# A change to a kernel

A Trainium2 kernel in raw Bass. Each change is traced through the code before it is run; then its result is given, and at the end why.

## The inputs

From the reference program:

~~~python
kernel_name = 'mk_adaln_d2_jaxref_r8_5f5e69'
~~~

The reference program's inputs, by name, type and shape:

~~~text
L0_attn_X: float32 [32, 256, 128]
L0_attn_W_q: float32 [128, 128]
L0_attn_W_k: float32 [128, 128]
L0_attn_W_v: float32 [128, 128]
L0_attn_b_q: float32 [128]
L0_attn_b_k: float32 [128]
L0_attn_b_v: float32 [128]
L0_ffn_w_gate: float32 [352, 128]
L0_ffn_w_up: float32 [352, 128]
L0_ffn_w_down: float32 [128, 352]
L0_c: float32 [32, 128]
L0_wmod: float32 [128, 768]
L1_attn_qkv_kernel: float32 [128, 384]
L1_attn_qkv_bias: float32 [1, 384]
L1_ffn_gate_w: float32 [8, 128]
L1_ffn_w1: float32 [8, 128, 704]
L1_ffn_w2: float32 [8, 704, 128]
L1_ffn_w3: float32 [8, 128, 704]
L1_c: float32 [32, 128]
L1_wmod: float32 [128, 768]
~~~

## The kernel

This version passes the check below. Parts that the changes do not touch are left out, as marked.

~~~python
from contextlib import ExitStack
import concourse.bass as bass
from concourse import mybir
F32 = mybir.dt.float32
F32R = mybir.dt.float32r
BF16 = mybir.dt.bfloat16
I32 = mybir.dt.int32
ACT = mybir.ActivationFunctionType
ALU = mybir.AluOpType
AX = mybir.AxisListType.X
P = 128
NB = 32
S = 256
PAIRS = NB // 2
TOK = 2 * S
TILES = TOK // P
QB = 16
FI = 352
FCH = ((0, 128), (128, 128), (256, 96))
NH = 16
HD = 8
NHP = 2 * NH
ROWS = 3 * HD
EXP = 4
MH = 704
FULL = MH // P
TAIL = MH - FULL * P
PAIRCH = 2 * FULL + 1
CHUNKS = EXP // 2 * PAIRCH
TAILCH = FULL
NEG = -1.0e30
SCALE0 = float(P) ** -0.5
SCALE1 = float(2 * P) ** -0.5
EPS = 1e-5
GRID = 1.5 * 2.0 ** 22
EXPONENT = 0x7F800000
BELOW_ONE = 1.0 - 2.0 ** -23
SMALL = 15
DVE_STEPS = 48
def front_plan():
    uses = [("T1", "A"), ("Q", "A"), ("K", "A"), ("V", "D")]
    uses += [("S0", "A"), ("S1", "A"), ("PT0", "A"), ("PT1", "A"), ("O", "D")]
    uses += [("T2", "A")]
    for t in range(TILES):
        uses += [(f"G{t}", "D"), (f"U{t}", "D"), ]
    uses += [(f"HT{t}", "A") for t in range(TILES)]
    uses += [("T3", "A"), ("LQ", "D"), ("LK", "D"), ("LV", "A")]
    for g in range(NHP // 4):
        uses += [(f"SA{g}", "D"), (f"SB{g}", "D"), (f"SC{g}", "D")]
    uses += [("MT", "D"), ("VT0", "A"), ("VT1", "A")]
    for g in range(NHP // 4):
        uses += [(f"TA{g}", "A"), (f"TB{g}", "A"), (f"TC{g}", "A")]
        if g % 2 and g > 1:
            uses += [(f"OT{(g - 3) // 2}", "D")]
    uses += [(f"OT{NHP // 8 - 1}", "D"), ("AT", "A"), ("T4", "A"), ("LG", "D")]
    return uses
USES = front_plan()
POS = {name: n for n, (name, _) in enumerate(USES)}
OWNER = dict(USES)
ORDER = {name: sum(1 for _, w in USES[:n] if w == who) + 1 for n, (name, who) in enumerate(USES)}
FREES = {who: sum(1 for _, w in USES if w == who) for who in "AD"}
assert len(USES) % 3 == 0
BESIDE = {"norm1": (0,), "root1": (1,), "scores": (2,), "norm2": (3,), "root2": (4,), "quantise_x": (5, 6, 7),
          "quantise_h": (8, 9, 10, 11, 12), "norm3": (13,), "root3": (14,), "stacking": (15, 16),
          "maxima": (17,), "rows": (18, 19), "root4": (20,), "routing": (21,)}
assert [ch for chunks in BESIDE.values() for ch in chunks] == list(range(CHUNKS))
class Turn:
    def __init__(self, reg, plus):
        self.reg, self.plus = reg, plus
    def scaled(self, n, plus=0):
        plus += self.plus * n
        return plus if self.reg is None else self.reg * n + plus
class Signal:
    def __init__(self, sem, n, step=1, credit=False):
        self.sem, self.n, self.step, self.credit = sem, n, step, n if credit else 0
        self.sent = 0
    def at(self, it, k):
        assert 1 <= k <= self.n
        return it.scaled(self.n * self.step, (self.credit + k) * self.step)
    def before(self, it, k):
        assert self.credit and 1 <= k <= self.n
        return it.scaled(self.n * self.step, k * self.step)
def adaln_two_blocks(nc, X, Wq, Wk, Wv, bq, bk, bv, w_gate, w_up, w_down, c0, wmod0,
                     qkv_w, qkv_b, gate_w, w1, w2, w3, c1, wmod1, out):
    with ExitStack() as ctx:
        def sb(name, shape, dt=F32):
            return ctx.enter_context(nc.sbuf_tensor(name, shape, dt))
        def bank(name):
            return ctx.enter_context(nc.psum_tensor(name, [P, 512], F32))
        def sem(name):
            return ctx.enter_context(nc.semaphore(name))
        def signal(name, n, step=1, credit=False):
            return Signal(sem(name), n, step, credit)
        front = [bank(f"front{i}") for i in range(3)]
        accum = bank("accum")
        gate_ps = [bank("gate_ps0"), bank("gate_ps1")]
        up_ps = bank("up_ps")
        y_ps = bank("y_ps")
        def fb(name):
            return front[POS[name] % 3]
        wg_hi, wg_lo = sb("wg_hi", [P, CHUNKS, P], F32R), sb("wg_lo", [P, CHUNKS, P], F32R)
        wu_hi, wu_lo = sb("wu_hi", [P, CHUNKS, P], F32R), sb("wu_lo", [P, CHUNKS, P], F32R)
        wd = sb("wd", [P, CHUNKS, P])
        q_stack = sb("q_stack", [P, NH, S], F32R)
        k_stack = sb("k_stack", [P, NH, S], F32R)
        arena = sb("arena", [P, 6144])
        def part(at, *shape):
            n = 1
            for x in shape:
                n *= x
            v = arena[:, at:at + n]
            if len(shape) == 2:
                v = v.rearrange("p (a b) -> p a b", a=shape[0])
            if len(shape) == 3:
                v = v.rearrange("p (a b c) -> p a b c", a=shape[0], b=shape[1])
            return v
        h1t, q0t, k0t = part(0, TOK), part(512, TOK), part(1024, TOK)
        v0 = part(1536, TILES, P)
        p0 = part(2048, TILES, S)
        p0t = part(3072, 2, 2 * S)
        hid = part(0, TILES * FI)
        qw1, qw2 = part(1408, TILES * FI), part(2816, TILES * FI)
        tanh0 = part(4224, 2, FI)
        hidt = part(4928, 2, 3 * P)
        h3t, v32 = part(0, TOK), part(512, TOK)
        probs = part(1024, 6, 512)
        o_t = part(0, 2, 512)
        att = part(4096, HD, 2 * NHP)
        att_rows = part(4608, HD, P)
        att_nat = part(5632, TILES, P)
        stage = [part(0, CHUNKS, P), part(3072, CHUNKS, P)]
        qk_vals = sb("qk_vals", [P, 4 * TOK])
        q_hi, q_lo, k_hi, k_lo = [qk_vals[:, TOK * i:TOK * (i + 1)].bitcast(F32R) for i in range(4)]
        vals = qk_vals[:].rearrange("p (n e) -> p n e", e=32)
        m_hi, m_lo = sb("m_hi", [NH, TOK], F32R), sb("m_lo", [NH, TOK], F32R)
        x_in = sb("x_in", [P, TILES, P])
        xr = sb("xr", [P, TILES, P])
        xh = sb("xh", [P, TILES, P])
        tmp = sb("tmp", [P, TILES, P])
        bc = sb("bc", [P, 2, 5 * P])
        gate_rows = sb("gate_rows", [P, 2, P])
# ... lines 142 to 159 left out
        ident_b = sb("ident_b", [P, P], BF16)
        mask_q, mask_k = sb("mask_q", [P, P], BF16), sb("mask_k", [P, P], BF16)
        one_zeros = sb("one_zeros", [P, 32 - HD])
        st6 = sb("st6", [P, TILES, 6])
        mv = sb("mv", [P, TILES, 2])
# ... lines 165 to 167 left out
        qam, qsc, qiv = sb("qam", [P, 88]), sb("qsc", [P, 88]), sb("qiv", [P, 88])
        mneg = sb("mneg", [P, 2 * NHP])
        rden = sb("rden", [P, 2 * NHP])
        lg, ex = sb("lg", [P, TILES, EXP]), sb("ex", [P, TILES, EXP])
# ... lines 172 to 178 left out
        mod_rows = nc.dram_tensor("mod_rows", [NB, 6 * P], F32).ap()
# ... lines 180 to 197 left out
        front_ready = signal("front_ready", len(USES))
        act_front = signal("act_front", FREES["A"], credit=True)
        dve_front = signal("dve_front", FREES["D"], credit=True)
        smax_ready = signal("smax_ready", 2)
        tanh0_ready = signal("tanh0_ready", TILES)
        accum_ready = signal("accum_ready", 5)
        accum_free = signal("accum_free", 5, credit=True)
# ... lines 205 to 226 left out
        def send(ins, s):
            s.sent += 1
            ins.then_inc(s.sem, s.step)
        def turns(eng, front, experts_alone):
            front(Turn(None, 0), None)
            with eng.Fori(0, PAIRS - 1) as it:
                front(Turn(it, 1), Turn(it, 0))
            experts_alone(Turn(None, PAIRS - 1))
        def credits(eng, *which):
            for s in which:
                eng.sem_inc(s.sem, s.n * s.step)
# ... lines 238 to 240 left out
        def maxima():
            return fb("MT")[0:NH, :].rearrange("c (t b r) -> c b t r", t=8, b=2)
        def by_batch(x):
            return x.rearrange("c (b t r) -> c b t r", b=2, t=8)
        def flat(stack):
            return stack[:].rearrange("p c s -> p (c s)").rearrange("p (n r) -> p r n", r=NHP)
        def stack_cols(stack, rows, h, half):
            b, r = h // NH, 2 * (h % NH) + half
            return flat(stack)[32 * b:32 * b + rows, r, :]
        def stack_both(stack, rows, h):
            b, r = h // NH, 2 * (h % NH)
            return flat(stack)[32 * b:32 * b + rows, r:r + 2, :]
# ... lines 253 to 259 left out
        def full_chunks(e):
            first = PAIRCH * (e // 2) + (FULL + 1) * (e % 2)
            return slice(first, first + FULL)
        def tail_chunk(e):
            return PAIRCH * (e // 2) + TAILCH
        def last_chunk(e):
            return tail_chunk(e) if e % 2 == 0 else PAIRCH * (e // 2 + 1) - 1
        block = ctx.enter_context(nc.Block())
        @block.sync
        def _(sp):
# ... lines 270 to 289 left out
            def columns(dst, w, e, loaded):
                full, tail, at = full_chunks(e), tail_chunk(e), TAIL * (e % 2)
                sp.dma_start(dst[:, full, :], w[e][:, 0:FULL * P].rearrange("d (k f) -> d k f", f=P)).then_inc(loaded, 16)
                sp.dma_start(dst[:, tail, at:at + TAIL], w[e][:, FULL * P:MH]).then_inc(loaded, 16)
# ... lines 294 to 305 left out
            def front_turn(it, _):
# ... lines 307 to 309 left out
                for stack, hi, lo, use, rows in ((q_stack, q_hi, q_lo, "LQ", "hhl"), (k_stack, k_hi, k_lo, "LK", "hlh")):
                    sp.wait_ge(dve_front.sem, dve_front.at(it, ORDER[use]))
                    for n, which in enumerate(rows):
                        src = hi if which == "h" else lo
                        for b in range(2):
                            at = 32 * b + HD * n
                            send(sp.dma_start(stack[at:at + HD, :, :].bitcast(F32), src[:, S * b:S * (b + 1)].bitcast(F32)), stacked)
                sp.wait_ge(act_front.sem, act_front.at(it, ORDER["LV"]))
                for b in range(2):
                    stack = (q_stack, k_stack)[b]
                    send(sp.dma_start(stack[64:64 + HD, :, :].bitcast(F32), v32[:, S * b:S * (b + 1)]), v_stacked)
                sp.wait_ge(dve_front.sem, dve_front.at(it, ORDER["MT"]))
                for n, src in enumerate((m_hi, m_lo)):
                    for b in range(2):
                        at = 32 * b + ROWS + n
                        send(sp.dma_start(q_stack[at:at + 1, :, :].bitcast(F32),
                                          src[:, S * b:S * (b + 1)].bitcast(F32)), m_stacked)
                sp.wait_ge(act_front.sem, act_front.at(it, ORDER["AT"]))
                for t in range(TILES):
                    send(sp.dma_start(att_nat[:, t, :],
# ... lines 330 to 335 left out
        def _(pool):
# ... lines 337 to 347 left out
            g.memset(one_zeros[:, 0:1], 1.0)
            g.memset(one_zeros[:, 1:32 - HD], 0.0).then_inc(s_pool, 1)
            g.memset(k_stack[0:64].bitcast(F32), 1.0).then_inc(s_pool, 1)
            pool.wait_ge(s_pool, 9)
            def front_turn(it, _):
                def root(n):
                    pool.wait_ge(var_ready.sem, var_ready.at(it, n))
                    send(g.tensor_tensor(rstd[:], ve[:], mhalf[:], ALU.pow), rstd_ready)
                root(1)
                root(2)
                root(3)
                pool.wait_ge(stacked.sem, stacked.at(it, 12))
                width = [P, 2 * NHP, 32 - HD]
                send(g.tensor_tensor(vals[:, :, HD:32], one_zeros[:].unsqueeze(1).to_broadcast(width),
                                     one_zeros[:, 1:2].unsqueeze(1).to_broadcast(width), ALU.add), vals_cleared)
                root(4)
            turns(pool, front_turn, lambda m: None)
        @block.scalar
        def _(act):
            a = nc.scalar.activation
            act.wait_ge(s_ld, 16 * SMALL)
            a(res[0:NB, 0:2, :], x_in[0:NB, 0:2, :], ACT.Tanh, scale=0.5).then_inc(s_act0, 1)
            act.wait_ge(s_ct, 1)
            a(sct, y_ps[:, 0:2 * NB], ACT.Copy).then_inc(s_sct, 1)
# ... lines 372 to 376 left out
            credits(act, act_front, stored)
            def modulated(dst, ps, scale, bias):
                for b in range(2):
                    last = a(dst[:, b], ps[:, b], ACT.Identity, scale=mp[:, scale, b:b + 1], bias=mp[:, bias, b:b + 1])
                return last
            def halves(x):
                return x.rearrange("p (b s) -> p b s", b=2)
            def experts(m, chunks):
                def tanh(ch):
                    act.wait_ge(g_ready.sem, g_ready.at(m, ch + 1))
                    if ch >= 2:
                        act.wait_ge(h_ready.sem, h_ready.at(m, ch - 1))
                    send(a(tt[:, ch % 2, :], gate_ps[ch % 2][:], ACT.Tanh, scale=0.5), tanh_ready)
                for ch in chunks:
                    if ch == 0:
                        tanh(0)
                    if ch + 1 < CHUNKS:
                        tanh(ch + 1)
            def experts_end(m):
                act.wait_ge(res_ready.sem, res_ready.at(m, 1))
                send(act.dma_start(o_v[bass.ds(m.scaled(1), 1)].rearrange("o t k d -> (o t) k d"), res[:]), stored)
            def front_turn(it, m):
                def beside(*stages):
                    for stage_ in stages:
                        if m:
                            experts(m, BESIDE[stage_])
                def arrives(use):
                    act.wait_ge(front_ready.sem, front_ready.at(it, POS[use] + 1))
                beside("norm1", "root1")
                act.wait_ge(mp_ready.sem, mp_ready.at(it, 1))
# ... lines 407 to 412 left out
                for b in range(2):
                    act.wait_ge(smax_ready.sem, smax_ready.at(it, b + 1))
                    for h in range(2):
                        t = 2 * b + h
                        last = a(p0[:, t, :], fb(f"S{b}")[:, S * h:S * (h + 1)], ACT.Exp, scale=SCALE0,
                                 bias=smax[:, t:t + 1], accum_out=rsum[:, t:t + 1])
                    send(last, act_front)
                for b in range(2):
                    arrives(f"PT{b}")
                    send(a(p0t[:, b, :], fb(f"PT{b}")[:], ACT.Copy), act_front)
                beside("norm2", "root2", "quantise_x")
                arrives("T2")
                send(a(xqt, fb("T2")[:], ACT.Copy), act_front)
                for t in range(TILES):
                    arrives(f"G{t}")
                    send(a(tanh0[:, t % 2, :], fb(f"G{t}")[:, 0:FI], ACT.Tanh, scale=0.5), tanh0_ready)
                beside("quantise_h")
                for t in range(TILES):
                    arrives(f"HT{t}")
                    a(hidt[:, t % 2, 0:2 * P], fb(f"HT{t}")[:, 0:2 * P], ACT.Copy)
                    n = FCH[2][1]
                    send(a(hidt[0:n, t % 2, 2 * P:3 * P], fb(f"HT{t}")[0:n, 2 * P:3 * P], ACT.Copy), act_front)
                beside("norm3", "root3")
                arrives("T3")
                send(modulated(h3t.rearrange("p (b t r) -> p b r t", b=2, t=8),
                               fb("T3")[:].rearrange("p (b r t) -> p b r t", b=2, t=8), 7, 6), act_front)
                for use, dst, col in (("LQ", q_hi, 2), ("LK", k_hi, 3)):
                    arrives(use)
                    send(a(dst, fb(use)[:], ACT.Identity, bias=cols[:, col:col + 1]), act_hi)
                arrives("LV")
                send(a(v32, fb("LV")[:], ACT.Identity, bias=cols[:, 4:5]), act_front)
                beside("stacking")
                arrives("MT")
                send(a(by_batch(m_hi[:]), maxima(), ACT.Copy), act_hi)
                act.wait_ge(vals_cleared.sem, vals_cleared.at(it, 1))
                for b in range(2):
                    arrives(f"VT{b}")
                    send(a(vals[:, NHP * b:NHP * (b + 1), 0:HD], fb(f"VT{b}")[:, 0:NHP * HD].rearrange("p (r e) -> p r e", e=HD), ACT.Copy), act_front)
                beside("maxima")
                def weighted_out(n):
                    act.wait_ge(accum_ready.sem, accum_ready.at(it, 2 + n))
                    if n >= 2:
                        arrives(f"OT{n - 2}")
                    send(a(o_t[:, n % 2, :], accum[:], ACT.Copy), accum_free)
                for g in range(NHP // 4):
                    for n, kind in enumerate("ABC"):
                        arrives(f"T{kind}{g}")
                        send(a(probs[:, 3 * (g % 2) + n, :], fb(f"T{kind}{g}")[:], ACT.Exp, scale=SCALE1), act_front)
                    if g % 2 == 0 and g:
                        weighted_out(g // 2 - 1)
                weighted_out(NHP // 8 - 1)
                arrives("AT")
                rows = att_rows[0:2 * NHP].rearrange("r t (c e o) -> r e o c t", e=HD // 2, o=2)
                for o in range(2):
                    last = a(rows[:, :, o], fb("AT")[2 * NHP * o:2 * NHP * (o + 1), :]
                             .rearrange("r (e c t) -> r e c t", e=HD // 2, t=8), ACT.Copy)
                send(last, act_front)
                beside("rows", "root4")
                arrives("T4")
                send(modulated(halves(h4[:]), halves(fb("T4")[:]), 10, 9), act_front)
                act.wait_ge(logit_ready.sem, logit_ready.at(it, 1))
                send(a(ex[:], lg[:], ACT.Exp), ex_ready)
                beside("routing")
                act.wait_ge(act_front.sem, act_front.at(it, ORDER["T4"]))
                if m:
                    act.wait_ge(u_ready.sem, u_ready.at(m, CHUNKS))
# ... lines 479 to 481 left out
            def experts_alone(m):
                experts(m, range(CHUNKS))
                experts_end(m)
# ... lines 485 to 487 left out
        def _(dve):
            v = nc.vector
            before = [0]
            def step0(ins):
                before[0] += 1
                ins.then_inc(s_pre, 1)
                dve.wait_ge(s_pre, before[0])
            def quantise(step, src, dst, w1_, w2_, n, between=lambda k: None):
                def blocks(x):
                    return x.rearrange("p (n q) -> p n q", q=QB)
                def per_block(x):
                    return x[:, 0:n].unsqueeze(2).to_broadcast([P, n, QB])
                a1, a2 = w1_[:, 0:n * QB], w2_[:, 0:n * QB]
                step(v.tensor_reduce(qam[:, 0:n], blocks(src), AX, ALU.max, apply_absolute_value=True))
                step(v.tensor_scalar(qsc[:, 0:n], qam[:, 0:n], 1.0 / 6.0, 1e-12, ALU.mult, ALU.max))
                step(v.reciprocal(qam[:, 0:n], qsc[:, 0:n]))
                step(v.tensor_scalar(qiv[:, 0:n], qam[:, 0:n], BELOW_ONE, None, ALU.mult))
# ... lines 505 to 515 left out
            def split(src, hi, lo):
                step0(v.tensor_copy(hi, src))
                return v.tensor_tensor(lo, src, hi.bitcast(F32), ALU.subtract)
            def clamp(g, dst, w1_, w2_):
                v.tensor_scalar(w1_, g, 0.0, 2.0, ALU.is_ge, ALU.mult)
                step0(v.tensor_copy(w2_, g))
                step0(v.scalar_tensor_tensor(w2_, w2_, -1.0, w2_, ALU.mult, ALU.max))
                step0(v.tensor_scalar(w2_, w2_, 0.25, None, ALU.max))
                step0(v.scalar_tensor_tensor(dst, w1_, -1.0, w2_, ALU.add, ALU.mult))
# ... lines 525 to 568 left out
            def rows_of(j):
                return bc[:, :, P * j:P * (j + 1)].unsqueeze(2).to_broadcast([P, 2, 2, P])
            def tiles(x):
                return x.rearrange("p (b h) d -> p b h d", b=2)
            def mix(m, e):
                dve.wait_ge(down_done.sem, down_done.at(m, last_chunk(e) + 1))
                for t in range(TILES):
                    y = y_ps[:, P * t:P * (t + 1)]
                    if e == 0:
                        last = v.tensor_scalar(mixed[:, t, :], y, cw[:, t, e:e + 1], None, ALU.mult)
                    else:
                        last = v.scalar_tensor_tensor(mixed[:, t, :], y, cw[:, t, e:e + 1], mixed[:, t, :], ALU.mult, ALU.add)
                send(last, y_free)
            def experts(m, chunks):
                for ch in chunks:
                    dve.wait_ge(tanh_ready.sem, tanh_ready.at(m, ch + 1))
                    send(v.scalar_tensor_tensor(tt[:, ch % 2, :], tt[:, ch % 2, :], 1.0, gate_ps[ch % 2][:], ALU.add, ALU.mult), g_free)
                    for e in range(EXP - 1):
                        if ch == last_chunk(e) + 2:
                            mix(m, e)
                    dve.wait_ge(u_ready.sem, u_ready.at(m, ch + 1))
                    if ch >= 2:
                        dve.wait_ge(down_done.sem, down_done.at(m, ch - 1))
                    dve.wait_ge(g_free.sem, g_free.at(m, ch + 1))
                    send(v.tensor_tensor(h32[:, ch % 3], tt[:, ch % 2, :], up_ps[:], ALU.mult), h_ready)
            def experts_end(m):
                mix(m, EXP - 1)
                dve.wait_ge(y_free.sem, y_free.at(m, EXP))
                dve.wait_ge(gate_rows_loaded.sem, gate_rows_loaded.at(m, 1))
                send(v.tensor_tensor(tiles(mixed[:]), tiles(mixed[:]),
                                     gate_rows[:].unsqueeze(2).to_broadcast([P, 2, 2, P]), ALU.mult), gated)
                dve.wait_ge(gated.sem, gated.at(m, 1))
                send(v.tensor_tensor(res[:], res[:], mixed[:], ALU.add), res_ready)
            def experts_alone(m):
                experts(m, range(CHUNKS))
                experts_end(m)
            def front_turn(it, m):
                def beside(stage_):
                    if m:
                        experts(m, BESIDE[stage_])
                def between(stage_):
                    def chunk(k):
                        if m:
                            experts(m, BESIDE[stage_][k:k + 1])
                    return chunk
                def step(ins):
                    send(ins, dve_step)
                    dve.wait_ge(dve_step.sem, dve_step.at(it, (dve_step.sent - 1) % DVE_STEPS + 1))
                def arrives(use):
                    dve.wait_ge(front_ready.sem, front_ready.at(it, POS[use] + 1))
                def own(s, k):
                    dve.wait_ge(s.sem, s.at(it, k))
# ... lines 621 to 643 left out
                for b in range(2):
                    arrives(f"S{b}")
                    step(v.tensor_reduce(smax[:, 2 * b:2 * b + 2], fb(f"S{b}")[:].rearrange("p (h k) -> p h k", h=2),
                                         AX, ALU.max, negate=True))
                    send(v.tensor_scalar(smax[:, 2 * b:2 * b + 2], smax[:, 2 * b:2 * b + 2], SCALE0, None, ALU.mult), smax_ready)
                arrives("O")
                step(v.reciprocal(rinv[:], rsum[:]))
                own(bc_loaded, 1)
                for t in range(TILES):
                    last = v.scalar_tensor_tensor(xr[:, t, :], fb("O")[:, P * t:P * (t + 1)], rinv[:, t:t + 1],
                                                  bc[:, t // 2, 0:P], ALU.mult, ALU.mult)
                send(last, dve_front)
                own(dve_front, ORDER["O"])
                step(v.tensor_tensor(xr[:], xr[:], x_in[:], ALU.add))
                beside("norm2")
                normalise(2, xr)
                own(xh_ready, 2)
                step(v.tensor_tensor(tiles(tmp[:]), tiles(xh[:]), rows_of(2), ALU.mult))
                step(v.tensor_tensor(tiles(tmp[:]), tiles(tmp[:]), rows_of(1), ALU.add))
                send(quantise(step, tmp[:].rearrange("p t d -> p (t d)"), xh[:].rearrange("p t d -> p (t d)"),
                              qw1, qw2, TOK // QB, between("quantise_x")), xq_ready)
                for t in range(TILES):
                    own(tanh0_ready, t + 1)
                    send(v.scalar_tensor_tensor(tanh0[:, t % 2, :], tanh0[:, t % 2, :], 1.0, fb(f"G{t}")[:, 0:FI],
                                                ALU.add, ALU.mult), dve_front)
                    arrives(f"U{t}")
                    own(dve_front, ORDER[f"G{t}"])
                    send(v.scalar_tensor_tensor(hid[:, FI * t:FI * (t + 1)], tanh0[:, t % 2, :], 0.5, fb(f"U{t}")[:, 0:FI],
                                                ALU.mult, ALU.mult), dve_front)
                own(dve_front, ORDER["U3"])
                send(quantise(step, hid, hid, qw1, qw2, TILES * FI // QB, between("quantise_h")), hq_ready)
                own(accum_ready, 1)
                send(v.tensor_tensor(tiles(tmp[:]), tiles(accum[:].rearrange("p (t d) -> p t d", d=P)), rows_of(3), ALU.mult), accum_free)
                own(accum_free, 1)
                step(v.tensor_tensor(xr[:], xr[:], tmp[:], ALU.add))
                beside("norm3")
                normalise(3, xr)
                for n, (use, hi, lo, col) in enumerate((("LQ", q_hi, q_lo, 2), ("LK", k_hi, k_lo, 3))):
                    own(act_hi, n + 1)
                    send(v.scalar_tensor_tensor(lo, fb(use)[:], cols[:, col:col + 1], hi.bitcast(F32),
                                                ALU.add, ALU.subtract), dve_front)
                beside("stacking")
                for g in range(NHP // 4):
                    halves = mneg[:, 8 * g:8 * g + 8].rearrange("p (h q) -> p q h", q=2)
                    arrives(f"SA{g}")
                    send(v.tensor_reduce(halves[:, 0, :], fb(f"SA{g}")[:].rearrange("p (h k) -> p h k", k=P),
                                         AX, ALU.max, negate=True), dve_front)
                    for n, kind in enumerate("BC"):
                        arrives(f"S{kind}{g}")
                        send(v.tensor_reduce(halves[:, 1, 2 * n:2 * n + 2], fb(f"S{kind}{g}")[:].rearrange("p (h k) -> p h k", k=S),
                                             AX, ALU.max, negate=True), dve_front)
                own(act_hi, 3)
                send(v.tensor_tensor(by_batch(m_lo[:]), maxima(),
                                     by_batch(m_hi[:].bitcast(F32)), ALU.subtract), dve_front)
                beside("maxima")
                for n in range(NHP // 8):
                    arrives(f"OT{n}")
                    num = fb(f"OT{n}")[:].rearrange("p (r e) -> p r e", e=32)
                    step(v.reciprocal(rden[:, 16 * n:16 * n + 16], num[:, :, HD]))
                    for k in range(2):
                        r = 16 * n + 8 * k
                        last = v.tensor_tensor(att[:, :, r:r + 8].rearrange("p e (j q) -> p q j e", q=2),
                                               num[:, 8 * k:8 * k + 8, 0:HD].rearrange("p (q j) e -> p q j e", q=2),
                                               rden[:, r:r + 8].rearrange("p (q j) -> p q j", q=2).unsqueeze(3).to_broadcast([P, 2, 4, HD]),
                                               ALU.mult)
                    send(last, dve_front)
                beside("rows")
                own(rows_back, TILES)
                step(v.tensor_tensor(tiles(tmp[:]), tiles(att_nat), rows_of(4), ALU.mult))
                send(v.tensor_tensor(xr[:], xr[:], tmp[:], ALU.add), x3_done)
                own(x3_done, 1)
                normalise(4, xr)
                arrives("LG")
                send(v.tensor_copy(lg[:], fb("LG")[:, 0:TILES * EXP].rearrange("p (t e) -> p t e", e=EXP)), dve_front)
                own(dve_front, ORDER["LG"])
                step(v.tensor_reduce(lmx[:], lg[:], AX, ALU.max))
                send(v.tensor_tensor(lg[:], lg[:], lmx[:].unsqueeze(2).to_broadcast([P, TILES, EXP]), ALU.subtract), logit_ready)
                beside("routing")
                own(ex_ready, 1)
                grid = [P, TILES, EXP, EXP]
                ex_j, ex_i = ex[:].unsqueeze(2).to_broadcast(grid), ex[:].unsqueeze(3).to_broadcast(grid)
                v.tensor_tensor(cmp_a[:], ex_j, ex_i, ALU.is_gt)
                step(v.tensor_tensor(cmp_b[:], ex_j, ex_i, ALU.is_equal))
                step(v.tensor_tensor(cmp_b[:], cmp_b[:], lower[:].unsqueeze(1).to_broadcast(grid), ALU.mult))
                step(v.tensor_tensor(cmp_a[:], cmp_a[:], cmp_b[:], ALU.add))
                step(v.tensor_reduce(lg[:], cmp_a[:], AX, ALU.add))
                step(v.scalar_tensor_tensor(picked[:], lg[:], 2.0, ex[:], ALU.is_lt, ALU.mult))
                step(v.tensor_reduce(lmx[:], picked[:], AX, ALU.add))
                step(v.reciprocal(rinv[:], lmx[:]))
                own(h4_hi_ready, 1)
                send(v.tensor_tensor(h4_lo[:], h4[:], h4_hi[:].bitcast(F32), ALU.subtract), lo_ready)
                if m:
                    experts_end(m)
                step(v.scalar_tensor_tensor(cw[:], picked[:], 0.5, rinv[:].unsqueeze(2).to_broadcast([P, TILES, EXP]),
                                            ALU.mult, ALU.mult))
                dve.wait_ge(stored.sem, stored.before(it, 1))
# ... lines 740 to 742 left out
        def _(pe):
            mm = nc.tensor.matmul
            def turn(dst, src, n=P, at=0):
                return nc.tensor.transpose(dst, src, ident[at:at + n, at:at + n])
# ... lines 747 to 756 left out
            mm(front[2][0:NB, 0:P], sct[:, NB:2 * NB], wmod_s[1][:, 2 * P:3 * P], start=True, stop=True)
            mm(front[2][0:NB, P:2 * P], sct[:, NB:2 * NB], wmod_s[1][:, 5 * P:6 * P], start=True, stop=True).then_inc(s_mod, 1)
            pe.wait_ge(s_fp4q, 1)
            for n in range(2):
# ... lines 761 to 769 left out
            def product(dst, w_hi, w_lo, x_hi, x_lo, start, stop):
                mm(dst, w_hi, x_hi, start=start, stop=False)
                mm(dst, w_lo, x_hi, start=False, stop=False)
                return mm(dst, w_hi, x_lo, start=False, stop=stop)
            def experts(m, chunks):
                def gate(ch):
                    pe.wait_ge(g_free.sem, g_free.at(m, ch - 1) if ch >= 2 else g_free.before(m, CHUNKS - 1 + ch))
                    send(product(gate_ps[ch % 2][:], wg_hi[:, ch, :], wg_lo[:, ch, :], h4_hi[:], h4_lo[:], True, True), g_ready)
                def up(ch):
                    pe.wait_ge(h_ready.sem, h_ready.at(m, ch) if ch else h_ready.before(m, CHUNKS))
                    send(product(up_ps[:], wu_hi[:, ch, :], wu_lo[:, ch, :], h4_hi[:], h4_lo[:], True, True), u_ready)
                def add_down(ch, rows, first, last_):
                    for t in range(TILES):
                        ins = mm(y_ps[:, P * t:P * (t + 1)], h32[rows, ch % 3, P * t:P * (t + 1)], wd[rows, ch, :],
                                 start=first and t == 0, stop=last_ and t == TILES - 1, skip_group_check=True)
                    return ins
# ... lines 786 to 809 left out
            def front_turn(it, m):
                def beside(*stages):
                    for stage_ in stages:
                        if m:
                            experts(m, BESIDE[stage_])
                def free(use):
                    n = POS[use] - 3
                    name, who = USES[n]
                    s = act_front if who == "A" else dve_front
                    pe.wait_ge(s.sem, s.at(it, ORDER[name]) if n >= 0 else s.before(it, ORDER[name]))
                def after(s, k):
                    pe.wait_ge(s.sem, s.at(it, k))
                def turn_tiles(use):
                    free(use)
                    for t in range(TILES):
                        last = turn(fb(use)[:, P * t:P * (t + 1)], xh[:, t, :])
                    send(last, front_ready)
# ... lines 827 to 866 left out
                for t in range(TILES):
                    for kind, w in (("G", wgt_s), ("U", wut_s)):
                        free(f"{kind}{t}")
                        send(mm(fb(f"{kind}{t}")[:, 0:FI], xqt[:, P * t:P * (t + 1)], w[:], start=True, stop=True), front_ready)
                beside("quantise_h")
                after(hq_ready, 1)
                def hidden_turned(t):
                    free(f"HT{t}")
                    for c, (c_at, c_n) in enumerate(FCH):
                        last = turn(fb(f"HT{t}")[0:c_n, P * c:P * (c + 1)], hid[:, FI * t + c_at:FI * t + c_at + c_n])
                    send(last, front_ready)
                def down0(t):
                    after(act_front, ORDER[f"HT{t}"])
                    if t == 0:
                        pe.wait_ge(accum_free.sem, accum_free.before(it, 5))
                    for c, (_, c_n) in enumerate(FCH):
                        last = mm(accum[:, P * t:P * (t + 1)], hidt[0:c_n, t % 2, P * c:P * (c + 1)], wdt_s[0:c_n, c, :],
                                  start=c == 0, stop=c == 2)
                    return last
                hidden_turned(0)
                for t in range(TILES):
                    if t + 1 < TILES:
                        hidden_turned(t + 1)
                    last = down0(t)
                send(last, accum_ready)
                beside("norm3", "root3")
                after(xh_ready, 3)
                turn_tiles("T3")
                after(act_front, ORDER["T3"])
                for r, use in enumerate(("LQ", "LK", "LV")):
                    free(use)
                    send(mm(fb(use)[:], wl_s[:, r, :], h3t, start=True, stop=True), front_ready)
                beside("stacking")
                after(stacked, 12)
                def masked(use, mask, cols_, n):
                    free(use)
                    mm(cols_, ident_b[:], mask[:].unsqueeze(1).to_broadcast([P, n, P]), start=True, stop=False,
                       skip_group_check=True)
                def add(dst, w, x):
                    return mm(dst, w, x, start=False, stop=True, skip_group_check=True)
                def by_two(use):
                    return fb(use)[:].rearrange("p (h k) -> p h k", k=S)
                for g in range(NHP // 4):
                    use = f"SA{g}"
                    masked(use, mask_q, fb(use)[:].rearrange("p (h k) -> p h k", k=P), 4)
                    for j in range(4):
                        h = 4 * g + j
                        last = add(fb(use)[:, P * j:P * (j + 1)], stack_cols(q_stack, ROWS, h, 0), stack_cols(k_stack, ROWS, h, 0))
                    send(last, front_ready)
                    for n, kind in enumerate("BC"):
                        use = f"S{kind}{g}"
                        masked(use, mask_q, by_two(use)[:, :, P:S], 2)
                        for j in range(2):
                            h = 4 * g + 2 * n + j
                            last = add(fb(use)[:, S * j:S * (j + 1)], stack_cols(q_stack, ROWS, h, 1), stack_both(k_stack, ROWS, h))
                        send(last, front_ready)
                after(dve_front, ORDER[f"SC{NHP // 4 - 1}"])
                after(v_stacked, 2)
                free("VT0")
                free("VT1")
                free("MT")
                for t in range(8):
                    last = mm(fb("MT")[0:NH, 2 * NHP * t:2 * NHP * (t + 1)], ident[:, t:P:8], mneg[:], start=True, stop=True)
                send(last, front_ready)
                for b in range(2):
                    stack = (q_stack, k_stack)[b]
                    for r in range(NHP):
                        last = turn(fb(f"VT{b}")[:, HD * r:HD * (r + 1)], flat(stack)[64:64 + HD, r, :].bitcast(F32), HD, 64)
                    send(last, front_ready)
                beside("maxima")
                after(m_stacked, 4)
                def turned_scores(g):
                    for n, kind in enumerate("AB"):
                        use = f"T{kind}{g}"
                        masked(use, mask_k, by_two(use)[:, :, 0:P], 2)
                        for j in range(2):
                            h = 4 * g + 2 * n + j
                            last = add(fb(use)[:, S * j:S * (j + 1)], stack_cols(k_stack, ROWS + 2, h, 0), stack_both(q_stack, ROWS + 2, h))
                        send(last, front_ready)
                    use = f"TC{g}"
                    masked(use, mask_k, fb(use)[:].rearrange("p (h k) -> p h k", k=P), 4)
                    for j in range(4):
                        h = 4 * g + j
                        last = add(fb(use)[:, P * j:P * (j + 1)], stack_cols(k_stack, ROWS + 2, h, 1), stack_cols(q_stack, ROWS + 2, h, 1))
                    send(last, front_ready)
                def weighted(g):
                    after(act_front, ORDER[f"TC{g}"])
                    if g % 2 == 0:
                        after(accum_free, 1 + g // 2)
                    for j in range(4):
                        h = 4 * g + j
                        early = probs[:, 3 * (g % 2) + j // 2, S * (j % 2):S * (j % 2 + 1)]
                        late = probs[:, 3 * (g % 2) + 2, P * j:P * (j + 1)]
                        c = S * (g % 2)
                        mm(accum[32 * j:32 * j + 32, c:c + S], vals[:, 2 * h, :], early, start=True, stop=False,
                           skip_group_check=True)
                        last = add(accum[32 * j:32 * j + 32, c + P:c + S], vals[:, 2 * h + 1, :], late)
                    if g % 2:
                        send(last, accum_ready)
                def weighted_turned(n):
                    after(accum_free, 2 + n)
                    free(f"OT{n}")
                    for k in range(4):
                        last = turn(fb(f"OT{n}")[:, P * k:P * (k + 1)], o_t[:, n % 2, P * k:P * (k + 1)])
                    send(last, front_ready)
                turned_scores(0)
                for g in range(NHP // 4):
                    if g + 1 < NHP // 4:
                        turned_scores(g + 1)
                    if g % 2 == 0 and g:
                        weighted_turned(g // 2 - 1)
                    weighted(g)
                weighted_turned(NHP // 8 - 1)
                after(dve_front, ORDER[f"OT{NHP // 8 - 1}"])
                free("AT")
                for e in range(HD // 2):
                    last = turn(fb("AT")[:, P * e:P * (e + 1)], att[:, 2 * e:2 * e + 2, :].rearrange("p e r -> p (e r)"))
                send(last, front_ready)
                beside("rows", "root4")
                after(xh_ready, 4)
                turn_tiles("T4")
                after(act_front, ORDER["T4"])
                free("LG")
                for t in range(TILES):
                    last = mm(fb("LG")[:, EXP * t:EXP * (t + 1)], h4[:, P * t:P * (t + 1)], gw_s[:], start=True, stop=True)
                send(last, front_ready)
                beside("routing")
            turns(pe, front_turn, lambda m: experts(m, range(CHUNKS)))
        for s in signals:
            assert s.sent == 2 * s.n, (s.sem, s.sent, s.n)
INPUTS = ['L0_attn_X', 'L0_attn_W_q', 'L0_attn_W_k', 'L0_attn_W_v', 'L0_attn_b_q', 'L0_attn_b_k', 'L0_attn_b_v',
          'L0_ffn_w_gate', 'L0_ffn_w_up', 'L0_ffn_w_down', 'L0_c', 'L0_wmod', 'L1_attn_qkv_kernel',
          'L1_attn_qkv_bias', 'L1_ffn_gate_w', 'L1_ffn_w1', 'L1_ffn_w2', 'L1_ffn_w3', 'L1_c', 'L1_wmod']
def kernel(**inputs):
    import numpy as np
    import concourse.bacc as bacc
    from concourse.bass_utils import run_bass_kernel_spmd
    nc = bacc.Bacc("TRN2", target_bir_lowering=False, num_devices=1)
    arrays, args = {}, []
    for name in INPUTS:
        a = np.ascontiguousarray(inputs[name])
        arrays[f"in_{name}"] = a
        args.append(nc.dram_tensor(f"in_{name}", a.shape, mybir.dt.from_np(a.dtype), kind="ExternalInput").ap())
    out = nc.dram_tensor("out_x", (NB, S, P), F32, kind="ExternalOutput").ap()
# ... lines 1011 to 1013 left out
~~~

## The check

Each version is built for the chip and then run in the instruction-level simulator with its race detector on. The run must end, and the outputs must be finite and agree with the reference within bounds. A version can fail by a data race, a semaphore race, a deadlock, NaN or inf, wrong values, a read of memory that it has not written, or a refusal by the build. The simulator fills memory that was never written with NaN and refuses most reads of bytes that still belong to an earlier tile. The race detector takes semaphore waits and drains, with what follows from them, as order. Queue order serves between TensorE's matmuls and transposes, except in the row-tile case below; on another engine it does not order a compute instruction's write after an earlier compute instruction's read, whatever the distance. It also counts as data races, when nothing orders them, two engines on one PSUM bank and 32-partition quadrant, reads included; two matmuls from different row tiles of one tiling mode into one bank and quadrant; and two Pool instructions in which different Q7 cores both read or both write the same 16 partitions, the cores being counted from each operand's start partition. A wait on an engine's compute instruction covers its earlier compute instructions. Most reads of SBUF or PSUM bytes last written under another tensor's name are refused, padding included.

## Change 1, to the kernel above

~~~diff
--- before.py
+++ after.py
@@ -36,6 +36,7 @@
 EXPONENT = 0x7F800000
 BELOW_ONE = 1.0 - 2.0 ** -23
 SMALL = 15
+PAIRED = NHP // 8
 DVE_STEPS = 48
 def front_plan():
     uses = [("T1", "A"), ("Q", "A"), ("K", "A"), ("V", "D")]
@@ -45,14 +46,16 @@
         uses += [(f"G{t}", "D"), (f"U{t}", "D"), ]
     uses += [(f"HT{t}", "A") for t in range(TILES)]
     uses += [("T3", "A"), ("LQ", "D"), ("LK", "D"), ("LV", "A")]
-    for g in range(NHP // 4):
-        uses += [(f"SA{g}", "D"), (f"SB{g}", "D"), (f"SC{g}", "D")]
+    for q in range(PAIRED):
+        for kind in "ABC":
+            uses += [(f"S{kind}{g}", "D") for g in (q, q + PAIRED)]
     uses += [("MT", "D"), ("VT0", "A"), ("VT1", "A")]
-    for g in range(NHP // 4):
-        uses += [(f"TA{g}", "A"), (f"TB{g}", "A"), (f"TC{g}", "A")]
-        if g % 2 and g > 1:
-            uses += [(f"OT{(g - 3) // 2}", "D")]
-    uses += [(f"OT{NHP // 8 - 1}", "D"), ("AT", "A"), ("T4", "A"), ("LG", "D")]
+    for q in range(PAIRED):
+        for kind in "ABC":
+            uses += [(f"T{kind}{g}", "A") for g in (q, q + PAIRED)]
+        if q:
+            uses += [(f"OT{q - 1}", "D")]
+    uses += [(f"OT{PAIRED - 1}", "D"), ("AT", "A"), ("T4", "A"), ("LG", "D")]
     return uses
 USES = front_plan()
 POS = {name: n for n, (name, _) in enumerate(USES)}
@@ -123,7 +126,7 @@
         tanh0 = part(4224, 2, FI)
         hidt = part(4928, 2, 3 * P)
         h3t, v32 = part(0, TOK), part(512, TOK)
-        probs = part(1024, 6, 512)
+        probs = [part(1024, 6, 512), sb("probs_odd", [P, 6, 512])]
         o_t = part(0, 2, 512)
         att = part(4096, HD, 2 * NHP)
         att_rows = part(4608, HD, P)
@@ -454,13 +457,14 @@
                     if n >= 2:
                         arrives(f"OT{n - 2}")
                     send(a(o_t[:, n % 2, :], accum[:], ACT.Copy), accum_free)
-                for g in range(NHP // 4):
+                for q in range(PAIRED):
                     for n, kind in enumerate("ABC"):
-                        arrives(f"T{kind}{g}")
-                        send(a(probs[:, 3 * (g % 2) + n, :], fb(f"T{kind}{g}")[:], ACT.Exp, scale=SCALE1), act_front)
-                    if g % 2 == 0 and g:
-                        weighted_out(g // 2 - 1)
-                weighted_out(NHP // 8 - 1)
+                        for half, g in enumerate((q, q + PAIRED)):
+                            arrives(f"T{kind}{g}")
+                            send(a(probs[q % 2][:, 3 * half + n, :], fb(f"T{kind}{g}")[:], ACT.Exp, scale=SCALE1), act_front)
+                    if q:
+                        weighted_out(q - 1)
+                weighted_out(PAIRED - 1)
                 arrives("AT")
                 rows = att_rows[0:2 * NHP].rearrange("r t (c e o) -> r e o c t", e=HD // 2, o=2)
                 for o in range(2):
@@ -683,28 +687,31 @@
                     send(v.scalar_tensor_tensor(lo, fb(use)[:], cols[:, col:col + 1], hi.bitcast(F32),
                                                 ALU.add, ALU.subtract), dve_front)
                 beside("stacking")
-                for g in range(NHP // 4):
-                    halves = mneg[:, 8 * g:8 * g + 8].rearrange("p (h q) -> p q h", q=2)
-                    arrives(f"SA{g}")
-                    send(v.tensor_reduce(halves[:, 0, :], fb(f"SA{g}")[:].rearrange("p (h k) -> p h k", k=P),
-                                         AX, ALU.max, negate=True), dve_front)
+                def halves(g):
+                    return mneg[:, 8 * g:8 * g + 8].rearrange("p (h q) -> p q h", q=2)
+                for q in range(PAIRED):
+                    for g in (q, q + PAIRED):
+                        arrives(f"SA{g}")
+                        send(v.tensor_reduce(halves(g)[:, 0, :], fb(f"SA{g}")[:].rearrange("p (h k) -> p h k", k=P),
+                                             AX, ALU.max, negate=True), dve_front)
                     for n, kind in enumerate("BC"):
-                        arrives(f"S{kind}{g}")
-                        send(v.tensor_reduce(halves[:, 1, 2 * n:2 * n + 2], fb(f"S{kind}{g}")[:].rearrange("p (h k) -> p h k", k=S),
-                                             AX, ALU.max, negate=True), dve_front)
+                        for g in (q, q + PAIRED):
+                            arrives(f"S{kind}{g}")
+                            send(v.tensor_reduce(halves(g)[:, 1, 2 * n:2 * n + 2], fb(f"S{kind}{g}")[:].rearrange("p (h k) -> p h k", k=S),
+                                                 AX, ALU.max, negate=True), dve_front)
                 own(act_hi, 3)
                 send(v.tensor_tensor(by_batch(m_lo[:]), maxima(),
                                      by_batch(m_hi[:].bitcast(F32)), ALU.subtract), dve_front)
                 beside("maxima")
-                for n in range(NHP // 8):
+                for n in range(PAIRED):
                     arrives(f"OT{n}")
                     num = fb(f"OT{n}")[:].rearrange("p (r e) -> p r e", e=32)
                     step(v.reciprocal(rden[:, 16 * n:16 * n + 16], num[:, :, HD]))
                     for k in range(2):
-                        r = 16 * n + 8 * k
+                        r = 8 * n + NHP * k
                         last = v.tensor_tensor(att[:, :, r:r + 8].rearrange("p e (j q) -> p q j e", q=2),
                                                num[:, 8 * k:8 * k + 8, 0:HD].rearrange("p (q j) e -> p q j e", q=2),
-                                               rden[:, r:r + 8].rearrange("p (q j) -> p q j", q=2).unsqueeze(3).to_broadcast([P, 2, 4, HD]),
+                                               rden[:, 16 * n + 8 * k:16 * n + 8 * k + 8].rearrange("p (q j) -> p q j", q=2).unsqueeze(3).to_broadcast([P, 2, 4, HD]),
                                                ALU.mult)
                     send(last, dve_front)
                 beside("rows")
@@ -906,21 +913,26 @@
                     return mm(dst, w, x, start=False, stop=True, skip_group_check=True)
                 def by_two(use):
                     return fb(use)[:].rearrange("p (h k) -> p h k", k=S)
-                for g in range(NHP // 4):
-                    use = f"SA{g}"
-                    masked(use, mask_q, fb(use)[:].rearrange("p (h k) -> p h k", k=P), 4)
+                for q in range(PAIRED):
+                    pair = (q, q + PAIRED)
+                    for g in pair:
+                        masked(f"SA{g}", mask_q, fb(f"SA{g}")[:].rearrange("p (h k) -> p h k", k=P), 4)
                     for j in range(4):
-                        h = 4 * g + j
-                        last = add(fb(use)[:, P * j:P * (j + 1)], stack_cols(q_stack, ROWS, h, 0), stack_cols(k_stack, ROWS, h, 0))
-                    send(last, front_ready)
+                        for g in pair:
+                            h = 4 * g + j
+                            last = add(fb(f"SA{g}")[:, P * j:P * (j + 1)], stack_cols(q_stack, ROWS, h, 0), stack_cols(k_stack, ROWS, h, 0))
+                            if j == 3:
+                                send(last, front_ready)
                     for n, kind in enumerate("BC"):
-                        use = f"S{kind}{g}"
-                        masked(use, mask_q, by_two(use)[:, :, P:S], 2)
+                        for g in pair:
+                            masked(f"S{kind}{g}", mask_q, by_two(f"S{kind}{g}")[:, :, P:S], 2)
                         for j in range(2):
-                            h = 4 * g + 2 * n + j
-                            last = add(fb(use)[:, S * j:S * (j + 1)], stack_cols(q_stack, ROWS, h, 1), stack_both(k_stack, ROWS, h))
-                        send(last, front_ready)
-                after(dve_front, ORDER[f"SC{NHP // 4 - 1}"])
+                            for g in pair:
+                                h = 4 * g + 2 * n + j
+                                last = add(fb(f"S{kind}{g}")[:, S * j:S * (j + 1)], stack_cols(q_stack, ROWS, h, 1), stack_both(k_stack, ROWS, h))
+                                if j == 1:
+                                    send(last, front_ready)
+                after(dve_front, ORDER[f"SC{2 * PAIRED - 1}"])
                 after(v_stacked, 2)
                 free("VT0")
                 free("VT1")
@@ -935,34 +947,38 @@
                     send(last, front_ready)
                 beside("maxima")
                 after(m_stacked, 4)
-                def turned_scores(g):
+                def turned_scores(q):
+                    pair = (q, q + PAIRED)
                     for n, kind in enumerate("AB"):
-                        use = f"T{kind}{g}"
-                        masked(use, mask_k, by_two(use)[:, :, 0:P], 2)
+                        for g in pair:
+                            masked(f"T{kind}{g}", mask_k, by_two(f"T{kind}{g}")[:, :, 0:P], 2)
                         for j in range(2):
-                            h = 4 * g + 2 * n + j
-                            last = add(fb(use)[:, S * j:S * (j + 1)], stack_cols(k_stack, ROWS + 2, h, 0), stack_both(q_stack, ROWS + 2, h))
-                        send(last, front_ready)
-                    use = f"TC{g}"
-                    masked(use, mask_k, fb(use)[:].rearrange("p (h k) -> p h k", k=P), 4)
+                            for g in pair:
+                                h = 4 * g + 2 * n + j
+                                last = add(fb(f"T{kind}{g}")[:, S * j:S * (j + 1)], stack_cols(k_stack, ROWS + 2, h, 0), stack_both(q_stack, ROWS + 2, h))
+                                if j == 1:
+                                    send(last, front_ready)
+                    for g in pair:
+                        masked(f"TC{g}", mask_k, fb(f"TC{g}")[:].rearrange("p (h k) -> p h k", k=P), 4)
                     for j in range(4):
-                        h = 4 * g + j
-                        last = add(fb(use)[:, P * j:P * (j + 1)], stack_cols(k_stack, ROWS + 2, h, 1), stack_cols(q_stack, ROWS + 2, h, 1))
-                    send(last, front_ready)
-                def weighted(g):
-                    after(act_front, ORDER[f"TC{g}"])
-                    if g % 2 == 0:
-                        after(accum_free, 1 + g // 2)
-                    for j in range(4):
-                        h = 4 * g + j
-                        early = probs[:, 3 * (g % 2) + j // 2, S * (j % 2):S * (j % 2 + 1)]
-                        late = probs[:, 3 * (g % 2) + 2, P * j:P * (j + 1)]
-                        c = S * (g % 2)
-                        mm(accum[32 * j:32 * j + 32, c:c + S], vals[:, 2 * h, :], early, start=True, stop=False,
-                           skip_group_check=True)
-                        last = add(accum[32 * j:32 * j + 32, c + P:c + S], vals[:, 2 * h + 1, :], late)
-                    if g % 2:
-                        send(last, accum_ready)
+                        for g in pair:
+                            h = 4 * g + j
+                            last = add(fb(f"TC{g}")[:, P * j:P * (j + 1)], stack_cols(k_stack, ROWS + 2, h, 1), stack_cols(q_stack, ROWS + 2, h, 1))
+                            if j == 3:
+                                send(last, front_ready)
+                def weighted(q):
+                    after(act_front, ORDER[f"TC{q + PAIRED}"])
+                    after(accum_free, 1 + q)
+                    for half, g in enumerate((q, q + PAIRED)):
+                        c = S * half
+                        for j in range(4):
+                            h = 4 * g + j
+                            early = probs[q % 2][:, 3 * half + j // 2, S * (j % 2):S * (j % 2 + 1)]
+                            late = probs[q % 2][:, 3 * half + 2, P * j:P * (j + 1)]
+                            mm(accum[32 * j:32 * j + 32, c:c + S], vals[:, 2 * h, :], early, start=True, stop=False,
+                               skip_group_check=True)
+                            last = add(accum[32 * j:32 * j + 32, c + P:c + S], vals[:, 2 * h + 1, :], late)
+                    send(last, accum_ready)
                 def weighted_turned(n):
                     after(accum_free, 2 + n)
                     free(f"OT{n}")
@@ -970,14 +986,14 @@
                         last = turn(fb(f"OT{n}")[:, P * k:P * (k + 1)], o_t[:, n % 2, P * k:P * (k + 1)])
                     send(last, front_ready)
                 turned_scores(0)
-                for g in range(NHP // 4):
-                    if g + 1 < NHP // 4:
-                        turned_scores(g + 1)
-                    if g % 2 == 0 and g:
-                        weighted_turned(g // 2 - 1)
-                    weighted(g)
-                weighted_turned(NHP // 8 - 1)
-                after(dve_front, ORDER[f"OT{NHP // 8 - 1}"])
+                for q in range(PAIRED):
+                    if q + 1 < PAIRED:
+                        turned_scores(q + 1)
+                    if q:
+                        weighted_turned(q - 1)
+                    weighted(q)
+                weighted_turned(PAIRED - 1)
+                after(dve_front, ORDER[f"OT{PAIRED - 1}"])
                 free("AT")
                 for e in range(HD // 2):
                     last = turn(fb("AT")[:, P * e:P * (e + 1)], att[:, 2 * e:2 * e + 2, :].rearrange("p e r -> p (e r)"))
~~~

### Trace

1. The hunks in order.
   - `PAIRED = NHP // 8` = 4.
   - `front_plan`: S and T uses are listed in pairs (q, q+4), and `OT{q-1}` is listed after T of q.
   - `probs`: a list of the arena part plus a new `probs_odd`, 12288 bytes per partition.
   - ACT exp loop: paired, with `weighted_out(q-1)` after it.
   - DVE: paired maxima, and `att` columns remapped.
   - PE: paired S matmuls, T matmuls, `weighted`, and the driving loop.

2. S order. The plan lists SA0, SA4, SB0, SB4, SC0, SC4, SA1 and so on. PE masks both of a pair, then adds with g inner, and sends at the last j, first g before second. The DVE loop takes the same order. `SB4` waits by `free` for SA0, which was sent earlier. `ORDER["SC7"]` is still the last S use. The counts agree.

3. Do the paired row tiles share a bank? For g < 4, h < 16, so b = 0 and rows start at 0. For g+4, b = 1 and rows start at 32. Neighbours in the plan differ by one position, hence sit in different banks of `POS[name] % 3`. A bank is reused only after `free`, which waits for its reader. The Trainium skill's rule that different row tiles may not access one bank at once is met.

4. `att` mapping. `weighted(q)` puts g = q in columns 0..255 and g = q+4 in 256..511. After the turn, k = 0 holds r from 8q and k = 1 holds r from 8(q+4) = 8q+32. The line `r = 8 * n + NHP * k` gives exactly these. `rden` is read at `16 * n + 8 * k`, as written.

5. `probs` reuse. ACT writes `probs[0]` again at q = 2, after `weighted_out(0)` has waited `accum_ready` 2, which `weighted(0)` sends. At q = 3 it writes `probs[1]` after `weighted_out(1)`. All 12 slices of a pair are written before `after(act_front, ORDER[f"TC{q + PAIRED}"])` passes, so no unwritten bytes are read. The space total cannot be formed from the printed allocations.

6. T order against PE order. Let a = POS of TA0.
   - Plan: T0 at a..a+5, T1 at a+6..a+11, OT0 at a+12, T2 at a+13..a+18, OT1 at a+19, T3 at a+20..a+25, OT2 at a+26, OT3 at a+27.
   - PE: `turned_scores(0)`; q=0: `turned_scores(1)`, `weighted(0)`; q=1: `turned_scores(2)`, then `weighted_turned(0)`; q=2: `turned_scores(3)`, `weighted_turned(1)`; then OT2, OT3.
   So PE sends T2 before OT0, while the plan has OT0 before T2. The old plan had `if g % 2 and g > 1` with `OT{(g - 3) // 2}`, giving T0..T3, OT0, as the old PE loop did. The new plan does not match its loop.

7. Does this deadlock? After T1, `front_ready` counts a+12 in this turn's numbering. `masked(TA2)` waits for TC1 (a+10) and `masked(TA6)` for TC5 (a+11); both are read by ACT. Their sends raise the count to a+14. `masked(TB2)` at a+15 waits for position a+12, which is DVE's OT0. DVE's `arrives("OT0")` needs a+13, which TA2's send supplies. So DVE goes on, and PE is released. No hang here.

8. What does DVE read there? Bank a%3, last written by TB5 (a+9) and never by OT0. TA2's send follows PE's wait for TC1, so ACT's read of TB5 is ordered before it, and TB2's write waits for DVE. The read is thus ordered, of written bytes of the same tensor, but holds raw scores.

9. Continuing: is there a race or a hang later?
   - ACT reaches TA2 at a+14, TA6 at a+15 (TB2's send), TB2 at a+16. TB6 waits for TA2; TC2 for TA6; TC6 for TB2. All pass; the count is a+18.
   - ACT needs a+19 for TC6. `weighted_turned(0)` waits for `accum_free` 2, given by `weighted_out(0)` before the T2 exps, and `free("OT0")` waits for TB5, long done. It writes bank a%3, where TC6 (a+18) lies unread, and its send makes a+19. ACT then exponentiates OT0's data in place of TC6. PE-to-PE order is queue order.
   - T3 repeats this: DVE reads OT1 at a+20 from the bank of TB6, and OT1 later overwrites TC7 in bank (a+1)%3 before its send makes a+26.
   - OT2 and OT3 come out at a+27 and a+28, in place, AT after them. `o_t[0]` is rewritten after ACT's wait for a+26, which covers OT0's transposes.
   No hang and no unordered access appears.

10. Are the values finite? DVE runs `v.reciprocal(rden[...], num[:, :, HD])` on TB5, then multiplies columns 0..7 of each 32-column block. TB had `mask_k` added on columns 0..127 of each 256. The filling lines of the mask are left out, but `NEG = -1.0e30` and the diagonal-block use indicate a triangular mask. For a partition just past the start of a block, say p = 32r+8, column 0 would be masked at about -1e30 while column 8 holds an ordinary score less its maximum. `att` then holds about 1e30 over a small number. Where the key is that query's maximum the divisor is near zero, and may be exactly zero, whose reciprocal is inf.

11. Where does that lead? `att` goes through AT, `att_rows` and `att_nat` into `xr`, then `normalise(4, xr)`. Values of 1e29 and more squared exceed fp32's range (about 3.4e38), so the variance is inf. The body of `normalise` is partly left out, but `mv` and `var_ready` feed `ALU.pow` as a variance.

12. Weighing. The order mismatch between plan and PE loop is certain on every schedule. It is neither a race nor a hang, since each wrong wait still orders accesses. DVE consumes masked raw scores as numerators and denominators, so huge numbers overflow in the reciprocal or the variance. The forecast is inf or NaN on the way; if the overflow were swallowed by a zero reciprocal root, merely wrong values would remain.

Verdict before the run: it produces NaN or inf (chance of passing: 3 in 100).

### Result

The version produced NaN or inf.

~~~text
NonfiniteError: rden has 64 nonfinite elements, 0.78125%
~~~

## Trying a fix

Steps 6, 8 and 10 found it: `OT{q-1}` is planned one pair too early, so reciprocals of raw scores make the nonfinite elements, 0.78125%, that the message reports in `rden`. The plan must follow PE's sends; moving its entries keeps the paired PE loop intact.

~~~diff
--- before.py
+++ after.py
@@ -54,7 +54,7 @@
         for kind in "ABC":
             uses += [(f"T{kind}{g}", "A") for g in (q, q + PAIRED)]
-        if q:
-            uses += [(f"OT{q - 1}", "D")]
-    uses += [(f"OT{PAIRED - 1}", "D"), ("AT", "A"), ("T4", "A"), ("LG", "D")]
+        if q > 1:
+            uses += [(f"OT{q - 2}", "D")]
+    uses += [(f"OT{PAIRED - 2}", "D"), (f"OT{PAIRED - 1}", "D"), ("AT", "A"), ("T4", "A"), ("LG", "D")]
     return uses
 USES = front_plan()
~~~

The plan becomes T0, T1, T2, OT0, T3, OT1, OT2, OT3, exactly PE's send order, so every count names its own bank. The number of uses and each engine's frees stay the same. `OT0` waits for TB6, and TB3 waits for `OT0`; both releases precede what they need, and `weighted_out` still finds its `accum_ready` counts. A value error in the remapped heads could have been hidden, but the mapping of `att` and `rden` agrees with the accumulator columns. Chance of passing: 93 in 100.

The patched version passed the check.

The run confirms that the reordered plan cures the fault; it was not run on a chip. It adds no wait, though some waits now name other uses, and it gives up no part of the pairing. "`OT{q-1}` is planned one pair too early" holds for OT0 and OT1 only: OT2 already followed T3. Calling `weighted_turned(q - 1)` before `turned_scores(q + 1)` in the PE loop would be another place to mend.

## Why change 1 failed

`front_ready` is a bare count, and `POS` is both that count and the bank index, so the plan must equal issue order; the rule comes from the code. Before the change the plan listed OT0 after the T uses of g = 3, as its PE loop sent them. A chip would meet the same counts and divide the same scores, so its results would be wrong too.

The trace in hindsight. Steps 6 to 8 decided it, and they hold.

One count is false: step 5 speaks of 12 slices of a pair, but `3 * half + n` gives 6, and 12 is the number in both `probs` buffers together. Nothing else rests on it. The sentence in step 3 that a bank is reused only after a wait for its reader does not hold for OT0 and OT1, which by step 9 overwrite TC6 and TC7 unread.

Step 10 rested partly on a guess about the unprinted mask, and step 11 on `normalise`, whose body it calls partly left out; in the printed code all of that body is left out. The result settles the open choice in step 12 between "the reciprocal or the variance": the reported tensor is `rden`, so the reciprocal.

The count of 64 stays unexplained. The reciprocal for OT0 takes 16 query columns, with at most one maximum per column unless keys tie.

The second damage in step 9, ACT exponentiating OT0's data for TC6 and OT1's for TC7, is absent from the patched version, whose plan order is PE's order.

To carry over. When a change regroups uses whose position in a plan serves as both semaphore count and bank index, write out the producer's issue order, including its one-group lookahead, and compare it with the plan entry by entry.
